# A change to a kernel

A Trainium2 kernel in raw Bass. Each change is traced through the code before it is run; then its result is given, and at the end why.

## The inputs

From the reference program:

~~~python
kernel_name = 'mk_adaln_d2_jaxref_r8_0a8568'
~~~

The reference program's inputs, by name, type and shape:

~~~text
L0_attn_x: float32 [8, 512, 128]
L0_attn_ddlerp_w: float32 [128, 128]
L0_attn_mix_r: float32 [128]
L0_attn_mix_k: float32 [128]
L0_attn_mix_v: float32 [128]
L0_attn_mix_g: float32 [128]
L0_attn_mix_w: float32 [128]
L0_attn_r_w: float32 [128, 128]
L0_attn_k_w: float32 [128, 128]
L0_attn_v_w: float32 [128, 128]
L0_attn_g_w: float32 [128, 128]
L0_attn_w_w: float32 [128, 128]
L0_attn_out_w: float32 [128, 128]
L0_attn_gn_weight: float32 [128]
L0_attn_gn_bias: float32 [128]
L0_ffn_ln_scale: float32 [128]
L0_ffn_ln_bias: float32 [128]
L0_ffn_gate_w: float32 [8, 128]
L0_ffn_Wg: float32 [8, 128, 256]
L0_ffn_Wu: float32 [8, 128, 256]
L0_ffn_Wd: float32 [8, 256, 128]
L0_ffn_sWg: float32 [128, 256]
L0_ffn_sWu: float32 [128, 256]
L0_ffn_sWd: float32 [256, 128]
L0_c: float32 [8, 128]
L0_wmod: float32 [128, 768]
L1_attn_pos_emb: float32 [1024, 128]
L1_attn_global_memory: float32 [1, 64, 128]
L1_attn_conv_w: float32 [128, 128, 4]
L1_attn_conv_b: float32 [128]
L1_attn_gate_w: float32 [256, 128]
L1_attn_gate_b: float32 [128]
L1_attn_out_w: float32 [128, 128]
L1_attn_out_b: float32 [128]
L1_ffn_Wgate: float32 [128, 8]
L1_ffn_bgate: float32 [8]
L1_ffn_W1: float32 [8, 128, 256]
L1_ffn_b1: float32 [8, 256]
L1_ffn_W2: float32 [8, 128, 256]
L1_ffn_b2: float32 [8, 256]
L1_ffn_Wg: float32 [8, 256, 256]
L1_ffn_bg: float32 [8, 256]
L1_ffn_Wl: float32 [8, 256, 256]
L1_ffn_bl: float32 [8, 256]
L1_ffn_W3: float32 [8, 256, 128]
L1_ffn_b3: float32 [8, 128]
L1_c: float32 [8, 128]
L1_wmod: float32 [128, 768]
~~~

## The kernel

This version passes the check below. Parts that the changes do not touch are left out, as marked.

~~~python
from contextlib import ExitStack
import concourse.bass as bass
from concourse import mybir
F32 = mybir.dt.float32
I32 = mybir.dt.int32
U32 = mybir.dt.uint32
ALU = mybir.AluOpType
ACT = mybir.ActivationFunctionType
AX = mybir.AxisListType.X
P = 128
NB, T = 8, 512
NT = T // P
H, DH = 16, 8
E, F = 8, 256
FC = F // P
# ... lines 16 to 18 left out
NHG = H // HG
CAP = NB * T + P
MAXB = 2 * NB * T // P + E
YPAD = 2 * NB * T
ROW = P + 2
HB = 4
PASSES = MAXB // (2 * HB)
L1 = PASSES * 2 * HB
# ... lines 27 to 31 left out
C_ID, C_CEN, C_AVG, C_ONE, C_TRI, C_HEAD, C_IOTA = 0, P, 2 * P, 3 * P, 4 * P, 5 * P, 5 * P + H
C_BASE = C_IOTA + E
C_DST = C_BASE + E
C_BLK = C_DST + 2 * NT
NC = C_BLK + MAXB
W_DD, W_R, W_K, W_V, W_G, W_W, W_O = range(7)
M_GA, M_SB, M_CB, M_GB = range(4)
def build(nc, io):
    nc.disable_value_cache = True
    with ExitStack() as ctx:
        def sb(name, shape, dt=F32):
            return ctx.enter_context(nc.sbuf_tensor(name, shape, dt))
        def sem(name):
            return ctx.enter_context(nc.semaphore(name))
        bank = [ctx.enter_context(nc.psum_tensor(f"bank{i}", [P, 512], F32)) for i in range(8)]
        consts = sb("consts", [P, NC])
        ident, center, avg = consts[:, C_ID:C_ID + P], consts[:, C_CEN:C_CEN + P], consts[:, C_AVG:C_AVG + P]
# ... lines 49 to 52 left out
        b12 = sb("b12", [P, E, 2 * F])
# ... lines 54 to 57 left out
        mrow = sb("mrow", [P, 4, P])
# ... lines 59 to 65 left out
        w0uv = sb("w0uv", [P, E, 2 * F])
        w0d = sb("w0d", [P, E, FC, P])
        w12 = sb("w12", [P, E, 2 * F])
        wgl = sb("wgl", [P, E, FC, 2 * F])
        w1d = sb("w1d", [P, E, FC, P])
        bgl = w0uv
        b3 = w0d[:, 0:4, :, :].rearrange("p a c n -> p (a c) n")
# ... lines 73 to 80 left out
        X = x[:, :, :]
        xh = sb("xh", [P, NT, P])
        hh = sb("hh", [P, 2, T])
        acc, h2T = hh[:, 0, :].rearrange("p (t d) -> p t d", t=NT), hh[:, 1, :]
        pay = sb("pay", [P, 2, NT, ROW])
# ... lines 86 to 95 left out
        oT = w0d_rows[:, 2, :]
# ... lines 97 to 104 left out
        region = sb("region", [P, H, T])
        xm = [region[:, 8 * i:8 * i + 8, :].rearrange("p a (c k) -> p (a c) k", k=2 * P) for i in range(2)]
        yin = rows[:, 6:8, :].rearrange("p a n -> p (a n)").rearrange("p (t k d) -> p t k d", t=NT, k=2)
        mods = region[0:NB, 0:4, :].rearrange("b (l x) n -> b l x n", l=2)[:, :, 0, :].rearrange("b l (k d) -> b l k d", k=4)
# ... lines 109 to 111 left out
        kv, st, rS, pr = (region[:, 2 * i:2 * i + 2, :] for i in range(4))
        late = wgl[:, :, :, :].rearrange("p e c n -> p (e c) n")
        xrs, xvs = (xr, late[:, 0, :]), (xv, late[:, 1, :])
        kSs, decs = (kS, late[:, 2, :]), (dec, late[:, 3, :])
        gss = (gs, late[:, 4, :])
        sq, accS = late[:, 5, :], late[:, 6, :]
        xa, xha, xd, on = (late[:, i, :].rearrange("p (t d) -> p t d", t=NT) for i in range(7, 11))
# ... lines 119 to 125 stand in the diff
        bT = rows[:, 8:10, :].rearrange("p a (c n) -> p (a c) n", c=2)
        bO = rows[:, 10:12, :].rearrange("p a (c n) -> p (a c) n", c=2)
        bG = region[:, 0:2, :].rearrange("p a (c n) -> p (a c) n", c=2)
        bY = region[:, 2:4, :].rearrange("p h (k d) -> p h k d", k=HB)
        bYb = region[:, 4, :].rearrange("p (k d) -> p k d", k=HB)
        gnr = sb("gnr", [P, 3, NT * H])
        owg = sb("owg", [P, P])
        obg = sb("obg", [1, P])
        lg = sb("lg", [P, NT, E])
        srt, ex = sb("srt", [P, NT, E]), sb("ex", [P, NT, E])
        idx = sb("idx", [P, NT, E], U32)
# ... lines 137 to 149 left out
        tab = sb("tab", [1, 2, MAXB], I32)
        padrow = sb("padrow", [1, E], I32)
        vaug = [sb(f"vaug{i}", [P, NT, H, DH + 1]) for i in range(2)]
        gaug = [sb(f"gaug{i}", [P, H, DH + 1]) for i in range(2)]
        eG = hh[:, :, :].rearrange("p a (h k) -> p a h k", h=HG)
        eL = sb("eL", [P, 2, HG, P])[:, :, :, :]
        eS = (eG, eL)
        mx = sb("mx", [P, 4, HG])
        pvn = y1[:, 0:2 * P].rearrange("p (s h c) -> p s h c", s=2, h=H)
        rec = sb("rec", [P, 2, H])
# ... lines 160 to 173 stand in the diff
                assert name in names, name
                self[name] = sem(name)
                return self[name]
        S = Semaphores()
# ... lines 178 to 180 left out
        def bc(ap, n, axis):
            ap = ap.unsqueeze(axis)
            shape = list(ap.shape)
            shape[axis] = n
            return ap.to_broadcast(shape)
        loads = [(consts[:, :], io["consts"]), (vecs[:, :], io["vecs"]), (cT[:, :, :], io["cT"]),
                 (wmod[:, :, :], io["wmod"]), (wa0[:, :, :], io["wa0"]), (gate0[:, :], io["gate0"]),
                 (gatec[:, 1, :], io["gate1"]), (rbias[:, 1, :], io["bgate"].partition_broadcast(P)),
                 (wsh[:, :], io["wsh"]), (wshd[:, :, :], io["wshd"]), (w0uv[:, :, :], io["w0uv"]),
                 (w0d[:, :, :, :], io["w0d"]),
                 (posT[:, :], io["posT"]), (convw[:, :, :], io["convw"]), (gtT[:, G:2 * G], io["gmT"]),
# ... lines 192 to 201 stand in the diff
        SCALE = float(DH) ** -0.5
        NU = NT * 2 * NHG
        STEP_OF, total_steps = {}, 0
# ... lines 205 to 211 left out
        def attention_rows(eng, front, step):
            front(0, 0)
            step(0, 0, True, False, True)
            with eng.Fori(0, NB // 2 - 1) as g:
                step(g * 2 + 1, 1, True, True, True)
# ... lines 217 to 222 stand in the diff
            step(0, 0, True, False, True, False)
            step(1, 1, True, True, True, False)
            step(2, 0, True, True, True, True)
            with eng.Fori(1, NB // 2 - 1) as g:
                step(g * 2 + 1, 1, True, True, True, True)
                step(g * 2 + 2, 0, True, True, True, True)
            step(NB - 1, 1, True, True, False, True)
            step(NB, 0, False, True, False, True)
# ... lines 231 to 236 stand in the diff
                sp.dma_start(dst, src).then_inc(S["load_w"], 16)
            sp.wait_ge(S["mod_done"], MOD_STEPS)
            sp.dma_start(io["mods"].rearrange("l b n -> b l n"), mods.rearrange("b l k d -> b l (k d)")).then_inc(S["mod_st"], 16)
            sp.wait_ge(S["mod_st"], 16)
# ... lines 241 to 263 stand in the diff
                sp.dma_start(xa, one(xsrc, b).squeeze(0)).then_inc(S["load_a"], 16)
            def front(b, p):
                load_a(b)
            def step(i, p, units, prev, nxt, prev2):
                if nxt:
                    sp.wait_ge(S["a_xh1"], i * NT + NT)
                    settled(sp)
                    load_a(i + 1)
                if prev2:
                    sp.dma_start(xd, one(xres, i - 2).squeeze(0)).then_inc(S["load_d"], 16)
                    sp.dma_start(mgd, one(io["mods"][0, :, M_GB * P:(M_GB + 1) * P], i - 2).squeeze(0).partition_broadcast(P)).then_inc(S["load_d"], 16)
                if prev:
                    sp.dma_start(X, one(xsrc, i - 1).squeeze(0)).then_inc(S["load_b0"], 16)
                    sp.dma_start(mrow[:, :, :].rearrange("p k d -> p (k d)"),
                                 one(io["mods"][0, :, :], i - 1).squeeze(0).partition_broadcast(P)).then_inc(S["load_b0"], 16)
                if prev2:
                    sp.wait_ge(S["b_x"], (i - 2) * 2 + 2)
                    settled(sp)
                    sp.dma_start(one(xres, i - 2).squeeze(0), xd).then_inc(S["st_x0"], 16)
                    sp.wait_ge(S["st_x0"], (i - 2) * 16 + 16)
                    settled(sp)
                if prev:
                    sp.wait_ge(S["a_h2"], (i - 1) * 2 + 2)
                    settled(sp)
                    sp.dma_start(one(xres, i - 1).squeeze(0), X).then_inc(S["st_a"], 16)
                    sp.wait_ge(S["st_a"], (i - 1) * 16 + 16)
# ... lines 290 to 298 stand in the diff
                sp.dma_start(mgb, one(io["mods"][0, :, M_GB * P:(M_GB + 1) * P], b).squeeze(0).partition_broadcast(P)).then_inc(S["load_f"], 16)
            def store_front(b):
                sp.wait_ge(S["c_x0"], b * 3 + 3)
                settled(sp)
                sp.dma_start(one(xres, b).squeeze(0), xf).then_inc(S["st_xf"], 16)
                sp.wait_ge(S["st_xf"], b * 16 + 16)
                settled(sp)
# ... lines 306 to 308 left out
            def step(i, p, units, prev, nxt):
# ... lines 310 to 313 left out
                if prev:
                    sp.dma_start(X, one(xres, i - 1).squeeze(0)).then_inc(S["load_k"], 16)
                    sp.dma_start(mrow[:, :, :].rearrange("p k d -> p (k d)"),
                                 one(io["mods"][1, :, :], i - 1).squeeze(0).partition_broadcast(P)).then_inc(S["load_k"], 16)
                if nxt:
                    store_front(i + 1)
                if prev:
                    sp.wait_ge(S["c_h2"], (i - 1) * 2 + 2)
                    settled(sp)
                    sp.dma_start(one(xres, i - 1).squeeze(0), X).then_inc(S["st_x1"], 16)
                    sp.wait_ge(S["st_x1"], (i - 1) * 16 + 16)
# ... lines 325 to 344 stand in the diff
            V = nc.vector
            def ln_stats(src, s, b, stats=stats, mv=mv):
                for t in range(NT):
                    V.bn_stats(stats[:, t, :], src[:, t, :]).then_inc(S[s], 1)
                v.wait_ge(S[s], b * 8 + 4)
                settled(v)
# ... lines 351 to 353 left out
            def router(layer, b, eps, half):
# ... lines 355 to 367 left out
                v.wait_ge(S["a_lg" if layer == 0 else "c_lg"], b + 1)
                if layer == 0:
                    v.wait_ge(S["a_rs3"], 2 * b + 2)
                    link(V.tensor_tensor(lg[:, :, :], ps, bc(rstd[:, :], E, 2), ALU.mult))
                    link(V.tensor_tensor(lg[:, :, :], lg[:, :, :], bc(rbias[:, 0, :], NT, 1), ALU.add))
                else:
                    link(V.tensor_tensor(lg[:, :, :], ps, bc(rbias[:, 1, :], NT, 1), ALU.add))
                settled(v)
                for t in range(NT):
                    link(V.max(srt[:, t, :], lg[:, t, :]), wait=t == NT - 1)
# ... lines 378 to 391 stand in the diff
                link(V.tensor_scalar(rsm[:, 1, :], rsm[:, 1, :], 1.0, None, ALU.add))
                link(V.reciprocal(rsm[:, 2, :], rsm[:, 1, :]))
                link(V.tensor_tensor(rsm[:, 3, :], rsm[:, 2, :], ex[:, :, 1], ALU.mult))
                link(V.tensor_copy(pay[:, :, :, P].rearrange("p k t -> p k t"), rsm[:, 2:4, :]))
            def place(layer, b):
                s = S["q_f"]
                n = [0]
                def link(ins):
                    n[0] += 1
                    ins.then_inc(s, 1)
                    v.wait_ge(s, (b + layer * NB) * Q_STEPS + n[0])
# ... lines 403 to 413 left out
                link(V.tensor_reduce(slotf[:, :, :].rearrange("p k t -> p (k t)"), oh[:, :, :, :].rearrange("p k t e -> p (k t) e"),
                                     axis=AX, op=ALU.add))
# ... lines 416 to 420 left out
            def tables(layer):
# ... lines 422 to 427 left out
                blk = consts[0:1, C_BLK:C_BLK + MAXB]
# ... lines 429 to 448 left out
            def experts(l):
                def m(x):
                    return S["m_" + x]
                def first(h):
                    for k in range(HB):
                        n = g * 2 * HB + h * HB + k
                        if l == 1:
                            v.wait_ge(m("up"), n + 1)
                            V.tensor_tensor(bS[:, k, :], bank[k][:, :], b12[:, bass.ds(ex_of[h][k], 1), :].squeeze(1), ALU.add).then_inc(m("s"), 1)
                            v.wait_ge(m("s"), n - L1 + 1)
                            V.tensor_tensor(bZ[:, k, :], bS[:, k, 0:F], bS[:, k, F:2 * F], ALU.mult).then_inc(m("z"), 1)
                        else:
                            v.wait_ge(m("g"), n + 1)
                            V.tensor_tensor(bZ[:, k, :], bG[:, k, :], bank[k][:, F:2 * F], ALU.mult).then_inc(m("z"), 1)
                def second(h):
                    for k in range(HB + 1):
                        n = g * 2 * HB + h * HB + k
                        if k < HB:
                            v.wait_ge(m("dn"), n - L1 + 1)
                            V.tensor_tensor(bS[:, k, :], bank[k][:, :], bgl[:, bass.ds(ex_of[h][k], 1), :].squeeze(1), ALU.add).then_inc(m("s2"), 1)
# ... lines 469 to 471 left out
                def last(h):
                    for k in range(HB):
                        n = g * 2 * HB + h * HB + k
                        v.wait_ge(m("out"), g * 2 * HB + (h + 1) * HB)
# ... lines 476 to 497 stand in the diff
                V.tensor_tensor(y, y, bc(gate, NT, 1), ALU.mult).then_inc(S[sem_], 1)
                v.wait_ge(S[sem_], 3 * b + 2)
                V.tensor_tensor(X, X, y, ALU.add).then_inc(S[sem_], 1)
                v.wait_ge(S[sem_], 3 * b + 3)
# ... lines 502 to 510 left out
            for i, w in enumerate((W_R, W_V)):
                for j in range(DH):
                    src = wa0[:, w, :].rearrange("p (h c) -> p h c", c=DH)[:, :, j]
# ... lines 514 to 564 left out
            def gate(b, p):
                v.wait_ge(S["a_tg"], b + 1)
                V.scalar_tensor_tensor(out=gss[p], in0=tg, scalar=1.0, in1=bank[2][:, :], op0=ALU.add,
                                       op1=ALU.mult).then_inc(S["a_gs"], 1)
# ... lines 569 to 608 left out
                V.tensor_tensor(h2, xh[:, :, :], bc(mrow[:, M_CB, :], NT, 1), ALU.mult).then_inc(S["a_h2"], 1)
                v.wait_ge(S["a_h2"], 2 * b + 1)
                V.tensor_tensor(h2, h2, bc(mrow[:, M_SB, :], NT, 1), ALU.add).then_inc(S["a_h2"], 1)
# ... lines 612 to 615 left out
                V.tensor_tensor(a_sb[:, c, :], s_sb[:, c, :], bank[(1, 5)[c]][:, :], ALU.mult).then_inc(S["b_a"], 1)
# ... lines 617 to 622 left out
                V.tensor_tensor(xd, xd, acc, ALU.add).then_inc(S["b_x"], 1)
# ... lines 624 to 688 left out
            def unit_max(b, u):
                src = (u // NHG) % 2
# ... lines 691 to 697 left out
            def less_max(b, u, first):
                src = (u // NHG) % 2
# ... lines 700 to 702 left out
                last = max(w for w in range(-NU, u) if (w % NU // NHG) % 2 == src and w % 2 == u % 2)
# ... lines 704 to 780 left out
            V.memset(eL, 0.0).then_inc(S["prep_v"], 1)
            v.wait_ge(S["prep_v"], 31)
# ... lines 783 to 793 stand in the diff
            def ln_scale(s_stats, s_rs, b, veps=veps, mv=mv, rstd=rstd):
                p.wait_ge(S[s_stats], 8 * b + 8)
                settled(p)
# ... lines 797 to 806 left out
            def scatter(l, b, k):
                if k == 0:
                    p.wait_ge(S["a_h2" if l == 0 else "c_h2"], 2 * b + 2)
                    p.wait_ge(S["q_f"], (b + l * NB) * Q_STEPS + Q_STEPS)
                else:
                    p.wait_ge(S["copied"], b + l * NB + 1)
# ... lines 813 to 830 stand in the diff
                ln_scale("a_st1", "a_rs1", b, vepsf, mvf, rstdf)
                normalise("a_xh1", b, xha, xa, mvf, rstdf)
            def decay(b, p_):
                p.wait_ge(S["a_tz"], b + 1)
                settled(p)
                G_.tensor_scalar(decs[p_], decs[p_], 1.0, DECAY, ALU.add, ALU.mult).then_inc(S["a_dec"], 1)
            def received(b, j, first):
# ... lines 838 to 915 left out
        def _(a):
            A = nc.scalar
# ... lines 918 to 961 left out
            def step(i, p, units, prev, nxt, prev2):
                n, b, c, q = i + 1, i - 1, i - 2, 1 - p
                for t in range(TICKS):
# ... lines 965 to 968 left out
                    if nxt:
# ... lines 970 to 976 left out
                            decay(n, q)
                        if t == 13:
# ... lines 979 to 986 stand in the diff
                    if prev:
                        if t == 7:
                            a.wait_ge(S["a_onT"], b + 1)
                            A.activation(y1, bank[5][:, :], ACT.Identity, scale=gnv[:, 0:1], bias=gnv[:, 1:2]).then_inc(S["a_y1"], 1)
                        if t == 14:
                            second_copy(0, b)
                            a.wait_ge(S["a_h2p"], b + 1)
                            A.activation(h2T, bank[5][:, :], ACT.Copy).then_inc(S["a_h2T"], 1)
            recurrent_rows(a, front, step)
            def experts(l):
                def m(x):
                    return S["m_" + x]
                def num(h, k):
# ... lines 1000 to 1006 stand in the diff
                def gate(h, k):
                    if l == 0:
                        a.wait_ge(m("up"), num(h, k) + 1)
                        A.activation(bG[:, k, :], bank[k][:, 0:F], ACT.Silu).then_inc(m("g"), 1)
                    else:
                        a.wait_ge(m("s2"), num(h, k) - L1 + 1)
                        A.activation(bG[:, k, :], bS[:, k, 0:F], ACT.Silu).then_inc(m("g"), 1)
                def weigh(h, k):
                    if l == 0:
                        a.wait_ge(m("out"), num(h, HB - 1) + 1)
                    else:
                        a.wait_ge(m("yb"), num(h, k) - L1 + 2)
                    src = bank[7][:, k * P:(k + 1) * P] if l == 0 else bYb[:, k, :]
# ... lines 1020 to 1058 stand in the diff
                A.activation(xTs[p], bank[2][:, :], ACT.Identity, scale=col(1, 1, b), bias=col(1, 0, b)).then_inc(S["c_hT"], 1)
            def compressed(b):
                a.wait_ge(S["c_conv"], b + 1)
                A.activation(gtT[:, 0:G], bank[2][:, 0:G], ACT.Identity, bias=vec(V_CONVB)).then_inc(S["c_comp"], 1)
            def local_values(b, p):
                a.wait_ge(S["c_va_t"], b + 1)
                A.activation(vaug[p][:, :, :, 0:DH].rearrange("p t h c -> p (t h) c"),
                             bank[2][:, :].rearrange("p (a c) -> p a c", c=DH), ACT.Copy).then_inc(S["c_va"], 1)
            def global_values(b, p):
                a.wait_ge(S["c_gaug_t"], b + 1)
                A.activation(gaug[p][:, :, 0:DH], bank[2][:, 0:P].rearrange("p (h c) -> p h c", c=DH), ACT.Copy).then_inc(S["c_gaug"], 1)
            def exps(b, u):
                src = (u // NHG) % 2
# ... lines 1072 to 1094 left out
            def step(i, p, units, prev, nxt):
                b, q = i - 1, 1 - p
                for u in range(NU):
# ... lines 1098 to 1116 left out
                    if prev:
                        if u == 18:
                            gate_tanh(b)
                        if u == 27:
                            second_copy(1, b)
                        if u == 28:
# ... lines 1123 to 1130 stand in the diff
        def _(t_):
            M = nc.tensor.matmul
            def tile(i):
                return slice(i * P, (i + 1) * P)
            def transposes(out_bank, src):
                for t in range(NT):
                    ins = nc.tensor.transpose(out_bank[:, tile(t)], src[:, t, :], ident)
# ... lines 1138 to 1182 left out
            def gate(b):
                mixed(b, bank[2], W_G, 1, "a_g")
# ... lines 1185 to 1207 left out
            def up(b, c):
                M(bank[(0, 2)[c]][:, :], wsh[:, tile(c)], h2T, start=True, stop=True)
                M(bank[(1, 5)[c]][:, :], wsh[:, F + c * P:F + (c + 1) * P], h2T, start=True, stop=True).then_inc(S["b_uv"], 1)
            def step(i, p, units, prev, nxt, prev2):
                a, b, c, q = i + 1, i - 1, i - 2, 1 - p
                for t in range(TICKS):
# ... lines 1214 to 1249 left out
                    if prev:
# ... lines 1251 to 1253 left out
                        if t == 9:
                            t_.wait_ge(S["a_owg"], b + 1)
                            t_.wait_ge(S["a_y"], b + 1)
                            if prev2:
                                t_.wait_ge(S["b_x"], 2 * c + 1)
                            project(bank[6], y1, 0).then_inc(S["a_proj"], 1)
                        if t == 14:
                            t_.wait_ge(S["a_h2"], 2 * b + 2)
                            transposes(bank[5], h2).then_inc(S["a_h2p"], 1)
            recurrent_rows(t_, front, step)
            def experts(l):
                def m(x):
                    return S["m_" + x]
# ... lines 1267 to 1285 stand in the diff
                    if k >= 2:
                        t_.wait_ge(m(s_free), n - 1)
                    for c in range(FC):
                        ins = nc.tensor.transpose(bank[5 + k % 2][:, tile(c)], src[:, k, tile(c)], ident)
                    ins.then_inc(m(s_out), 1)
                def second(h, k):
                    t_.wait_ge(m("zT"), num(h, k) + 1)
                    for c in range(FC):
                        ins = M(bank[k][:, :], bT[:, k, tile(c)], wgl[:, bass.ds(ex_of[h][k], 1), c, :].squeeze(1), start=c == 0, stop=c == FC - 1)
                    ins.then_inc(m("dn"), 1)
                def out(h, k):
                    t_.wait_ge(m("zT" if l == 0 else "oT"), num(h, k) - l * L1 + 1)
                    if k == 0:
                        t_.wait_ge(m("y" if l == 0 else "yb"), num(h, 0) - l * L1 + 1)
                    w = w0d if l == 0 else w1d
                    for c in range(FC):
# ... lines 1302 to 1330 stand in the diff
                            turn(h, 0, bO, "o", "to", "oT")
                            turn(h, 1, bO, "o", "to", "oT")
                            out(h, 0)
                            turn(h, 2, bO, "o", "to", "oT")
                            out(h, 1)
# ... lines 1336 to 1349 stand in the diff
                transposes(bank[2], xhf).then_inc(S["c_tr"], 1)
            def compress(b, p):
                t_.wait_ge(S["c_xT"], b + 1)
                for k in range(4):
                    ins = M(bank[2][:, 0:G], convw[:, k, :], xTs[p][:, k:4 * G:4], start=k == 0, stop=k == 3)
# ... lines 1355 to 1360 left out
            def global_values(b):
                t_.wait_ge(S["c_va"], b + 1)
                nc.tensor.transpose(bank[2][:, 0:P], gtT[:, :], ident).then_inc(S["c_gaug_t"], 1)
            def scores(b, p, u, first):
                t, src, hg = u // (2 * NHG), (u // NHG) % 2, u % NHG
                last = max(w for w in range(-NU, u) if score_bank(w) == score_bank(u))
# ... lines 1367 to 1378 left out
            def turn(b, u, first):
                src = (u // NHG) % 2
                t_.wait_ge(S["c_exp"], steps(b, u))
                if u >= 2 or not first:
                    t_.wait_ge(S["c_ev"], b * NU + u - 1)
                for h in range(HG):
                    ins = nc.tensor.transpose(bank[3 + u % 2][:, tile(h)], eS[src][:, u % 2, h, :], ident)
                ins.then_inc(S["c_tr2"], 1)
            def values(b, p, u):
                t, src, hg = u // (2 * NHG), (u // NHG) % 2, u % NHG
# ... lines 1389 to 1458 left out
def kernel(**inputs):
# ... lines 1460 to 1464 left out
    ins = {}
# ... lines 1466 to 1486 left out
    pad = np.zeros((2 * E * P, ROW), np.float32)
# ... lines 1488 to 1506 left out
    io = {n: nc.dram_tensor("in_" + n, a.shape, F32, kind="ExternalInput").ap() for n, a in ins.items()}
    io["out"] = nc.dram_tensor("out_x", (NB, T, P), F32, kind="ExternalOutput").ap()
    io["xres"] = nc.dram_tensor("xres", (NB, T, P), F32, kind="Internal").ap()
    io["mods"] = nc.dram_tensor("mods", (2, NB, 4 * P), F32, kind="Internal").ap()
    io["slots"] = nc.dram_tensor("slots", (E * CAP + E * P, ROW), F32, kind="Internal").ap()
    io["y"] = nc.dram_tensor("y", (YPAD + 2 * E * P, P), F32, kind="Internal").ap()
# ... lines 1513 to 1515 left out
~~~

## The check

Each version is built for the chip and then run in the instruction-level simulator with its race detector on. The run must end, and the outputs must be finite and agree with the reference within bounds. A version can fail by a data race, a semaphore race, a deadlock, NaN or inf, wrong values, a read of memory that it has not written, or a refusal by the build. The simulator fills memory that was never written with NaN and refuses most reads of bytes that still belong to an earlier tile.

## Change 1, to the kernel above

~~~diff
--- before.py
+++ after.py
@@ -119,7 +119,8 @@
         mgd = late[:, 11, 0:P]
         s_sb = late[:, 12:14, :]
         a_sb = late[:, 14:16, :]
-        xin = sb("xin", [P, 2, HB, ROW])
+        xins = (sb("xin", [P, 2, HB, ROW])[:, :, :, :],
+                region[:, 5:8, :].rearrange("p a n -> p (a n)")[:, 0:2 * HB * ROW].rearrange("p (h k n) -> p h k n", h=2, k=HB))
         bxT = rows[:, 0:2, :]
         bS = rows[:, 2:6, :]
         bZ = rows[:, 6:8, :].rearrange("p a (c n) -> p (a c) n", c=2)
@@ -160,14 +161,15 @@
         names = ("settled prep_q load_w load_x stored silu_c mod_mm mod_ev mod_done mod_st load_m prep_p prep_v small_mm small_ev "
                  "a_st1 a_rs1 a_xh1 a_tr a_hT a_d a_dd a_t1 a_t2 a_e a_A a_B a_xr a_xv a_k a_kS a_z a_tz a_dec a_g "
                  "a_tg a_gs a_vrep a_rrep a_kv a_scan a_rS a_pr a_acc a_sq a_gn a_on a_onT a_y1 a_owg a_y a_proj a_x "
-                 "a_st2 a_rs2 a_xh2 a_h2 a_st3 a_rs3 a_h2p a_h2T a_lg r0 r0d r0x "
-                 "b_uv b_su b_a b_y b_acc b_x load_xr load_y load_ym c_x0 st_x0 st_x1 st_xf load_f load_k load_a load_b0 load_d st_a a_ac f_x pad load_b "
-                 "m_tab q_m q_p q_f sc0 sc1 pay_free copied "
+                 "a_st2 a_rs2 a_xh2 a_h2 a_st3 a_rs3 a_h2p a_h2T a_lg r0 r_sorted r_exp "
+                 "b_uv b_su b_a b_y b_acc b_x c_x0 st_x0 st_x1 st_xf load_f load_k load_a load_b0 load_d st_a a_ac f_x pad load_b "
+                 "m_tab q_m q_p q_f scattered pay_free copied "
                  "c_st1 c_rs1 c_xh1 c_tr c_hT c_xT c_conv c_comp c_gaug_t c_gaug c_gm c_xm c_va_t c_va "
                  "c_S c_mx c_sub c_exp c_tr2 c_ev c_pv c_rec c_nrm c_ntr c_nev c_gate c_tm c_dl c_mix c_oT c_owg "
                  "c_proj c_x c_st2 c_rs2 c_xh2 c_h2p c_h2T c_lg r1 r1d r1x r1t r1w "
                  "c_h2").split()
-        M_NAMES = "ldA ldB scA scB tin xT up s z tz zT dn s2 g o to oT out yb y".split()
+        M_NAMES = "ld00 ld01 ld10 ld11 sc00 sc01 sc10 sc11 tin xT up s z tz zT dn s2 g o to oT out yb y".split()
+        names += [f"load_y{b}" for b in range(NB // 2)]
         names += ["m_" + n for n in M_NAMES]
         class Semaphores(dict):
             def __missing__(self, name):
@@ -192,10 +194,13 @@
                  (gwT[:, :, :], io["gwT"]), (wo1[:, :], io["wo1"]), (outb[:, :], io["outb"]),
                  (w12[:, :, :], io["w12"]), (w1d[:, :, :, :], io["w1d"]),
                  (io["slots"][E * CAP:E * CAP + E * P, :], io["padrows"][E * P:2 * E * P, :])]
-        late_loads = [(b12[:, :, :], io["b12"]), (bgl[:, :, :], io["bgl"]), (b3, io["b3"])]
+        LOADS_B = 5
         rows_of = lambda ap: ap.rearrange("b (t p) d -> b p t d", p=P)
         xsrc, xres = rows_of(io["x"]), rows_of(io["xres"])
         yres = io["y"][0:YPAD, :].rearrange("(b t p k) d -> b p t k d", b=NB, t=NT, k=2)
+        xall = region[:, NB:2 * NB, :].rearrange("p b (t d) -> p b t d", t=NT)
+        gball = w0d[:, 4:8, :, :].rearrange("p a c n -> p (a c) n")
+        yall = wgl[:, :, :, :].rearrange("p b c (t d) -> p b (c t d)", d=P).rearrange("p b (t k d) -> p b t k d", t=NT, k=2)
         xout = io["out"].rearrange("b (t p) d -> b p t d", p=P)
         SCAT = 2 * NT * 16
         TAB_STEPS, Q_STEPS, MOD_STEPS = 17, 12, 6
@@ -217,6 +222,16 @@
                 step(g * 2 + 2, 0, True, True, True)
             step(NB - 1, 1, True, True, False)
             step(NB, 0, False, True, False)
+        def passes(eng, l, body):
+            with eng.Fori(0, PASSES // 2) as i:
+                body(i * 2 + l * PASSES, i, 0, False)
+                body(i * 2 + (l * PASSES + 1), i, 1, False)
+            body((l + 1) * PASSES - 1, PASSES // 2, 0, True)
+        def uses(l, i, p):
+            return i + l * ((PASSES + 1) // 2 - p)
+        def blk(ap, l, g, h, k):
+            n = (g - l * PASSES) * 2 * HB + h * HB + k
+            return ap[:, n:n + 1] if isinstance(n, int) else ap[:, bass.ds(n, 1)]
         TICKS = 2 * DH
         def recurrent_rows(eng, front, step):
             front(0, 0)
@@ -231,6 +246,9 @@
             step(NB + 1, 1, False, False, False, True)
         def settled(eng):
             eng.sem_inc(S["settled"], 1)
+        def pad_rows(eng, e):
+            r = eng.value_load(padrow[0:1, e:e + 1], min_val=e * CAP, max_val=e * CAP + NB * T)
+            eng.dma_start(io["slots"][bass.ds(r, P), :], io["padrows"][e * P:(e + 1) * P, :]).then_inc(S["pad"], 16)
         @block.sync
         def _(sp):
             for dst, src in loads:
@@ -241,23 +259,34 @@
             def load_mods(l, b):
                 sp.dma_start(mrow[:, :, :].rearrange("p k d -> p (k d)"),
                              io["mods"][l, bass.ds(b, 1), :].squeeze(0).partition_broadcast(P)).then_inc(S["load_m"], 16)
-            def blocks(l):
+            def blocks(l, then=()):
                 sp.wait_ge(S["m_tab"], (l + 1) * TAB_STEPS)
-                sp.wait_ge(S[f"sc{l}"], NB * SCAT)
-                for e in range(E):
-                    r = sp.value_load(padrow[0:1, e:e + 1], min_val=e * CAP, max_val=e * CAP + NB * T)
-                    sp.dma_start(io["slots"][bass.ds(r, P), :], io["padrows"][e * P:(e + 1) * P, :]).then_inc(S["pad"], 16)
+                sp.wait_ge(S["scattered"], (l + 1) * NB * SCAT)
+                for e in range(E // 2):
+                    pad_rows(sp, e)
                 sp.wait_ge(S["pad"], (l + 1) * E * 16)
-                def load_half(h, block_of):
+                def load_half(g, p, h):
                     for k in range(HB):
-                        r = sp.value_load(tab[0:1, 0, block_of(h * HB + k)], min_val=0, max_val=E * CAP + (E - 1) * P)
-                        sp.dma_start(xin[:, h, k, :], io["slots"][bass.ds(r, P), :]).then_inc(S["m_ld" + "AB"[h]], 16)
-                for h in range(2):
-                    load_half(h, lambda i: slice(i, i + 1))
-                with sp.Fori(l * PASSES + 1, (l + 1) * PASSES) as g:
+                        r = sp.value_load(blk(tab[0:1, 0, :], l, g, h, k), min_val=0, max_val=E * CAP + (E - 1) * P)
+                        sp.dma_start(xins[p][:, h, k, :], io["slots"][bass.ds(r, P), :]).then_inc(S[f"m_ld{p}{h}"], 16)
+                def load_next(g, i, p):
                     for h in range(2):
-                        sp.wait_ge(S["m_sc" + "AB"[h]], g * 16 * HB)
-                        load_half(h, lambda i: bass.ds((g - l * PASSES) * 2 * HB + i, 1))
+                        sp.wait_ge(S[f"m_sc{p}{h}"], uses(l, i, p) * 16 * HB)
+                        settled(sp)
+                        load_half(g, p, h)
+                for p in range(2):
+                    for h in range(2):
+                        load_half(l * PASSES + p, p, h)
+                for dst, src in then:
+                    sp.dma_start(dst, src).then_inc(S["load_b"], 16)
+                with sp.Fori(1, PASSES // 2) as i:
+                    load_next(i * 2 + l * PASSES, i, 0)
+                    load_next(i * 2 + (l * PASSES + 1), i, 1)
+                load_next((l + 1) * PASSES - 1, PASSES // 2, 0)
+            def all_scattered(l):
+                for p in range(2):
+                    for h in range(2):
+                        sp.wait_ge(S[f"m_sc{p}{h}"], uses(l + 1, 0, p) * 16 * HB)
             def one(ap, b):
                 return ap[b:b + 1] if isinstance(b, int) else ap[bass.ds(b, 1)]
             def load_a(b):
@@ -290,9 +319,9 @@
                     settled(sp)
             recurrent_rows(sp, front, step)
             sp.dma_start(wgl[:, :, :, :], io["wgl"]).then_inc(S["load_b"], 16)
+            sp.dma_start(b12[:, :, :], io["b12"].partition_broadcast(P)).then_inc(S["load_b"], 16)
             blocks(0)
-            for half in "AB":
-                sp.wait_ge(S["m_sc" + half], PASSES * 16 * HB)
+            all_scattered(0)
             def load_front(b):
                 sp.dma_start(xf, one(xres, b).squeeze(0)).then_inc(S["load_f"], 16)
                 sp.dma_start(yin, one(yres, b).squeeze(0)).then_inc(S["load_f"], 16)
@@ -325,20 +354,16 @@
                     settled(sp)
             attention_rows(sp, front, step)
             sp.wait_ge(S["q_f"], 2 * NB * Q_STEPS)
-            for dst, src in late_loads:
-                sp.dma_start(dst, src.partition_broadcast(P)).then_inc(S["load_b"], 16)
-            blocks(1)
-            for half in "AB":
-                sp.wait_ge(S["m_sc" + half], 2 * PASSES * 16 * HB)
-            sp.sem_inc(S["stored"], 16)
-            with sp.Fori(0, NB) as b:
-                sp.wait_ge(S["stored"], b * 16 + 16)
-                sp.dma_start(X, xres[bass.ds(b, 1), :, :, :].squeeze(0)).then_inc(S["load_xr"], 16)
-                sp.dma_start(yin, yres[bass.ds(b, 1), :, :, :, :].squeeze(0)).then_inc(S["load_y"], 16)
-                load_mods(1, b)
+            blocks(1, [(bgl[:, :, :], io["bgl"].partition_broadcast(P)), (b3, io["b3"].partition_broadcast(P)),
+                       (gball, io["mods"][1, :, M_GB * P:(M_GB + 1) * P].partition_broadcast(P))]
+                      + [(xall[:, b, :, :], xres[b]) for b in range(NB)])
+            all_scattered(1)
+            for b in range(NB):
+                sp.dma_start(yall[:, b, :, :, :], yres[b]).then_inc(S[f"load_y{b // 2}"], 16)
+            for b in range(NB):
                 sp.wait_ge(S["f_x"], b * 3 + 3)
-                sp.dma_start(xout[bass.ds(b, 1), :, :, :].squeeze(0), X).then_inc(S["stored"], 16)
-            sp.wait_ge(S["stored"], NB * 16 + 16)
+                sp.dma_start(xout[b], xall[:, b, :, :]).then_inc(S["stored"], 16)
+            sp.wait_ge(S["stored"], NB * 16)
         Xf = X.rearrange("p t d -> p (t d)")
         @block.vector
         def _(v):
@@ -378,14 +403,14 @@
                 settled(v)
                 for t in range(NT):
                     link(V.max_index(idx[:, t, :], srt[:, t, :], lg[:, t, :]), wait=t == NT - 1)
-                V.tensor_tensor(ex[:, :, :], srt[:, :, :], bc(srt[:, :, 0], E, 2), ALU.subtract).then_inc(S[f"r{layer}d"], 1)
+                V.tensor_tensor(ex[:, :, :], srt[:, :, :], bc(srt[:, :, 0], E, 2), ALU.subtract).then_inc(S["r_sorted"], 1)
                 link(V.tensor_copy(idxf[:, :, :], idx[:, :, :]))
                 for k in range(2):
                     link(V.tensor_tensor(oh[:, k, :, :], bc(iota, NT, 1), bc(idxf[:, :, k], E, 2), ALU.is_equal))
                 V.tensor_tensor(msum[:, :, :], oh[:, 0, :, :], oh[:, 1, :, :], ALU.add).then_inc(S["q_m"], 1)
                 assert n[0] == R_STEPS[layer] - 6, n[0]
             def weights(layer, b, eps, link):
-                v.wait_ge(S[f"r{layer}x"], b + 1)
+                v.wait_ge(S["r_exp"], b + layer * NB + 1)
                 link(V.tensor_reduce(rsm[:, 0, :], ex[:, :, :], axis=AX, op=ALU.add))
                 link(V.scalar_tensor_tensor(out=rsm[:, 1, :], in0=rsm[:, 0, :], scalar=eps, in1=ex[:, :, 1],
                                             op0=ALU.mult, op1=ALU.add))
@@ -476,22 +501,26 @@
                         V.tensor_tensor(bYb[:, k, :], bank[7][:, k * P:(k + 1) * P], b3[:, bass.ds(ex_of[h][k], 1), :].squeeze(1), ALU.add).then_inc(m("yb"), 1)
                 v.wait_ge(m("tab"), (l + 1) * TAB_STEPS)
                 if l == 1:
-                    v.wait_ge(S["load_b"], 16 * len(late_loads) + 16)
+                    v.wait_ge(S["load_b"], 16 * (LOADS_B + NB))
                     v.sem_inc(m("yb"), 1)
-                with v.Fori(l * PASSES, (l + 1) * PASSES) as g:
-                    ex_of = [[v.value_load(tab[0:1, 1, bass.ds((g - l * PASSES) * 2 * HB + h * HB + k, 1)], min_val=0, max_val=E - 1)
-                              for k in range(HB)] for h in range(2)] if l else None
-                    for h in range(2):
-                        if l == 0:
-                            first(h)
-                    if l == 1:
+                def body(g_, i, p, last_):
+                    nonlocal g, ex_of
+                    g = g_
+                    if l == 0:
+                        first(0)
+                        first(1)
+                    else:
+                        ex_of = [[v.value_load(blk(tab[0:1, 1, :], l, g, h, k), min_val=0, max_val=E - 1)
+                                  for k in range(HB)] for h in range(2)]
                         first(0)
                         second(0)
                         first(1)
                         last(0)
                         second(1)
                         last(1)
-            def add_experts(b, sem_, X, gate):
+                g = ex_of = None
+                passes(v, l, body)
+            def add_experts(b, sem_, X, gate, yin=yin):
                 y = yin[:, :, 0, :]
                 V.tensor_tensor(y, y, yin[:, :, 1, :], ALU.add).then_inc(S[sem_], 1)
                 v.wait_ge(S[sem_], 3 * b + 1)
@@ -783,11 +812,9 @@
             attention_rows(v, front, step)
             tables(1)
             experts(1)
-            with v.Fori(0, NB) as b:
-                v.wait_ge(S["load_xr"], 16 * b + 16)
-                v.wait_ge(S["load_y"], 16 * b + 16)
-                v.wait_ge(S["load_m"], 16 * b + 16)
-                add_experts(b, "f_x", X, mrow[:, M_GB, :])
+            for b in range(NB):
+                v.wait_ge(S[f"load_y{b // 2}"], 32)
+                add_experts(b, "f_x", xall[:, b, :, :], gball[:, b, :], yall[:, b, :, :, :])
         @block.gpsimd
         def _(p):
             G_ = nc.gpsimd
@@ -813,18 +840,19 @@
                 settled(p)
                 for t in range(NT):
                     p.indirect_dma_start(io["slots"], bass.IndirectOffsetOnAxis(ap=slot[:, k, t:t + 1], axis=0),
-                                         pay[:, k, t, :], None).then_inc(S[f"sc{l}"], 16)
+                                         pay[:, k, t, :], None).then_inc(S["scattered"], 16)
             def scattered(l, b):
-                p.wait_ge(S[f"sc{l}"], b * SCAT + SCAT)
+                p.wait_ge(S["scattered"], (b + l * NB) * SCAT + SCAT)
                 p.sem_inc(S["pay_free"], 1)
             def results(l):
-                with p.Fori(l * PASSES, (l + 1) * PASSES) as g:
-                    for h, half in enumerate("AB"):
+                def body(g, i, par, last):
+                    for h in range(2):
                         for k in range(HB):
                             p.wait_ge(S["m_y"], g * 2 * HB + h * HB + k + 2)
                             settled(p)
-                            p.indirect_dma_start(io["y"], bass.IndirectOffsetOnAxis(ap=xin[:, h, k, P + 1:P + 2].bitcast(U32), axis=0),
-                                                 bY[:, h, k, :], None).then_inc(S["m_sc" + half], 16)
+                            p.indirect_dma_start(io["y"], bass.IndirectOffsetOnAxis(ap=xins[par][:, h, k, P + 1:P + 2].bitcast(U32), axis=0),
+                                                 bY[:, h, k, :], None).then_inc(S[f"m_sc{par}{h}"], 16)
+                passes(p, l, body)
             p.wait_ge(S["mod_done"], MOD_STEPS)
             p.sem_inc(S["pay_free"], 1)
             def norm_first(b):
@@ -979,8 +1007,8 @@
                             gate_tanh(n)
                     if prev2:
                         if t == 1:
-                            a.wait_ge(S["r0d"], c + 1)
-                            A.activation(ex[:, :, :], ex[:, :, :], ACT.Exp).then_inc(S["r0x"], 1)
+                            a.wait_ge(S["r_sorted"], c + 1)
+                            A.activation(ex[:, :, :], ex[:, :, :], ACT.Exp).then_inc(S["r_exp"], 1)
                             for k in range(FC):
                                 a.wait_ge(S["b_uv"], c * FC + k + 1)
                                 A.activation(s_sb[:, k, :], bank[(0, 2)[k]][:, :], ACT.Silu).then_inc(S["b_su"], 1)
@@ -1000,7 +1028,7 @@
                     return g * 2 * HB + h * HB + k
                 def inputs_T(h):
                     a.wait_ge(m("tin"), 2 * g + h + 1)
-                    A.activation(bxT[:, h, :], bank[4][:, :], ACT.Copy).then_inc(m("xT"), 1)
+                    A.activation(bxT[:, h % 2, :], bank[4][:, :], ACT.Copy).then_inc(m("xT"), 1)
                 def turned(h, k, s_in, s_out):
                     a.wait_ge(m(s_in), num(h, k) + 1 - (L1 if s_in == "to" else 0))
                     A.activation(bT[:, k, :], bank[5 + k % 2][:, 0:2 * P], ACT.Copy).then_inc(m(s_out), 1)
@@ -1020,39 +1048,56 @@
                     A.activation(bY[:, h, k, :], src, ACT.Copy, scale=xin[:, h, k, P:P + 1]).then_inc(m("y"), 1)
                 if l == 0:
                     a.sem_inc(m("y"), 1)
-                with a.Fori(l * PASSES, (l + 1) * PASSES) as g:
+                def gates(*hk):
+                    for h, k in hk:
+                        gate(h, k)
+                def weighs(h):
+                    for k in range(HB):
+                        weigh(h, k)
+                def z_T(*hk):
+                    for h, k in hk:
+                        turned(h, k, "tz", "zT")
+                def body(g_, i_, p, last):
+                    nonlocal g, xin
+                    g, xin = g_, xins[p]
                     if l == 0:
-                        for h in range(2):
-                            inputs_T(h)
-                            for k in range(HB):
-                                gate(h, k)
-                                if k >= 2:
-                                    turned(h, k - 2, "tz", "zT")
-                            for k in range(HB - 2, HB):
-                                turned(h, k, "tz", "zT")
-                            for k in range(HB):
-                                weigh(h, k)
+                        gates((0, 0), (0, 1), (0, 2), (0, 3))
+                        inputs_T(1)
+                        z_T((0, 0), (0, 1), (0, 2))
+                        gate(1, 0)
+                        z_T((0, 3))
+                        gates((1, 1), (1, 2), (1, 3))
+                        weighs(0)
+                        if not last:
+                            inputs_T(2)
+                        z_T((1, 0), (1, 1), (1, 2), (1, 3))
+                        weighs(1)
                     else:
                         def middle(h):
-                            turned(h, 0, "tz", "zT")
-                            turned(h, 1, "tz", "zT")
+                            z_T((h, 0), (h, 1))
                             gate(h, 0)
-                            turned(h, 2, "tz", "zT")
+                            z_T((h, 2))
                             gate(h, 1)
-                            turned(h, 3, "tz", "zT")
-                            gate(h, 2)
-                            gate(h, 3)
+                            z_T((h, 3))
+                            gates((h, 2), (h, 3))
                         def end(h):
                             for k in range(HB):
                                 turned(h, k, "to", "oT")
-                            for k in range(HB):
-                                weigh(h, k)
-                        inputs_T(0)
+                            weighs(h)
                         inputs_T(1)
                         middle(0)
                         end(0)
                         middle(1)
+                        if not last:
+                            inputs_T(2)
                         end(1)
+                a.wait_ge(S["m_tab"], (l + 1) * TAB_STEPS)
+                a.wait_ge(S["scattered"], (l + 1) * NB * SCAT)
+                for e in range(E // 2, E):
+                    pad_rows(a, e)
+                g, xin = l * PASSES, None
+                inputs_T(0)
+                passes(a, l, body)
             experts(0)
             def modulate_front(b, p):
                 a.wait_ge(S["c_tr"], b + 1)
@@ -1123,8 +1168,8 @@
                             a.wait_ge(S["c_h2p"], b + 1)
                             A.activation(h2T1, bank[2][:, :], ACT.Copy).then_inc(S["c_h2T"], 1)
                         if u == 30:
-                            a.wait_ge(S["r1d"], b + 1)
-                            A.activation(ex[:, :, :], ex[:, :, :], ACT.Exp).then_inc(S["r1x"], 1)
+                            a.wait_ge(S["r_sorted"], b + NB + 1)
+                            A.activation(ex[:, :, :], ex[:, :, :], ACT.Exp).then_inc(S["r_exp"], 1)
             attention_rows(a, front, step)
             experts(1)
         @block.tensor
@@ -1267,19 +1312,22 @@
                 def num(h, k):
                     return g * 2 * HB + h * HB + k
                 def inputs_T(h):
-                    t_.wait_ge(m(("ldA", "ldB")[h]), (g + 1) * 16 * HB)
+                    q = par ^ (h // 2)
+                    x_ = xins[q]
+                    t_.wait_ge(m(f"ld{q}{h % 2}"), (uses(l, i + (h // 2) * par, q) + 1) * 16 * HB)
                     for k in range(HB):
-                        ins = nc.tensor.transpose(bank[4][:, tile(k)], xin[:, h, k, 0:P], ident)
+                        ins = nc.tensor.transpose(bank[4][:, tile(k)], x_[:, h % 2, k, 0:P], ident)
                     ins.then_inc(m("tin"), 1)
-                def up(h):
-                    t_.wait_ge(m("xT"), 2 * g + h + 1)
-                    for k in range(HB):
-                        w = (w0uv if l == 0 else w12)[:, bass.ds(ex_of[h][k], 1), :].squeeze(1)
-                        if h and l == 0:
-                            t_.wait_ge(m("z"), num(h, k) - HB + 1)
-                        if h and l == 1:
-                            t_.wait_ge(m("s2"), num(h, k) - L1 - HB + 1)
-                        M(bank[k][:, :], bxT[:, h, tile(k)], w, start=True, stop=True).then_inc(m("up"), 1)
+                def up(h, k):
+                    if k == 0:
+                        ex_of[h] = [t_.value_load(blk(tab[0:1, 1, :], l, g, h, k), min_val=0, max_val=E - 1) for k in range(HB)]
+                        t_.wait_ge(m("xT"), 2 * g + h + 1)
+                    w = (w0uv if l == 0 else w12)[:, bass.ds(ex_of[h][k], 1), :].squeeze(1)
+                    if h and l == 0:
+                        t_.wait_ge(m("z"), num(h, k) - HB + 1)
+                    if h and l == 1:
+                        t_.wait_ge(m("s2"), num(h, k) - L1 - HB + 1)
+                    M(bank[k][:, :], bxT[:, h, tile(k)], w, start=True, stop=True).then_inc(m("up"), 1)
                 def turn(h, k, src, s_in, s_out, s_free):
                     n = num(h, k) - (L1 if s_in == "o" else 0)
                     t_.wait_ge(m(s_in), n + 1)
@@ -1302,29 +1350,45 @@
                         ins = M(bank[7][:, tile(k)], bT[:, k, tile(c)], w[:, bass.ds(ex_of[h][k], 1), c, :].squeeze(1), start=c == 0, stop=c == FC - 1)
                     ins.then_inc(m("out"), 1)
                 t_.wait_ge(S["m_tab"], (l + 1) * TAB_STEPS)
-                with t_.Fori(l * PASSES, (l + 1) * PASSES) as g:
-                    ex_of = [[t_.value_load(tab[0:1, 1, bass.ds((g - l * PASSES) * 2 * HB + h * HB + k, 1)], min_val=0, max_val=E - 1)
-                              for k in range(HB)] for h in range(2)]
+                def ups(h):
+                    for k in range(HB):
+                        up(h, k)
+                def z_turn(*hk):
+                    for h, k in hk:
+                        turn(h, k, bZ, "z", "tz", "zT")
+                def body(g_, i_, p, last):
+                    nonlocal g, i, par
+                    g, i, par = g_, i_, p
                     if l == 0:
-                        for h in range(2):
-                            inputs_T(h)
-                            up(h)
-                            turn(h, 0, bZ, "z", "tz", "zT")
-                            turn(h, 1, bZ, "z", "tz", "zT")
-                            out(h, 0)
-                            turn(h, 2, bZ, "z", "tz", "zT")
-                            out(h, 1)
-                            turn(h, 3, bZ, "z", "tz", "zT")
-                            out(h, 2)
-                            out(h, 3)
+                        ups(0)
+                        inputs_T(1)
+                        z_turn((0, 0), (0, 1))
+                        out(0, 0)
+                        z_turn((0, 2))
+                        up(1, 0)
+                        out(0, 1)
+                        z_turn((0, 3))
+                        up(1, 1)
+                        out(0, 2)
+                        up(1, 2)
+                        out(0, 3)
+                        up(1, 3)
+                        if not last:
+                            inputs_T(2)
+                        z_turn((1, 0), (1, 1))
+                        out(1, 0)
+                        z_turn((1, 2))
+                        out(1, 1)
+                        z_turn((1, 3))
+                        out(1, 2)
+                        out(1, 3)
                     else:
                         def middle(h):
-                            turn(h, 0, bZ, "z", "tz", "zT")
-                            turn(h, 1, bZ, "z", "tz", "zT")
+                            z_turn((h, 0), (h, 1))
                             second(h, 0)
-                            turn(h, 2, bZ, "z", "tz", "zT")
+                            z_turn((h, 2))
                             second(h, 1)
-                            turn(h, 3, bZ, "z", "tz", "zT")
+                            z_turn((h, 3))
                             second(h, 2)
                             second(h, 3)
                         def end(h):
@@ -1336,14 +1400,18 @@
                             turn(h, 3, bO, "o", "to", "oT")
                             out(h, 2)
                             out(h, 3)
-                        inputs_T(0)
-                        up(0)
+                        ups(0)
                         inputs_T(1)
                         middle(0)
-                        up(1)
+                        ups(1)
                         end(0)
                         middle(1)
+                        if not last:
+                            inputs_T(2)
                         end(1)
+                g, i, par, ex_of = l * PASSES, 0, 0, [None, None]
+                inputs_T(0)
+                passes(t_, l, body)
             experts(0)
             def front_T(b):
                 t_.wait_ge(S["c_xh1"], 4 * b + 4)
~~~

### Trace

1. Hunks in order.
   - `xin` becomes `xins`: an SBUF tensor plus a view of `region[:, 5:8]`.
   - Names: `ldA/ldB/scA/scB` become `ld00..ld11` and `sc00..sc11`. `sc0/sc1` merge into `scattered`, the `r*d`/`r*x` pairs into `r_sorted`/`r_exp`, and `load_y0..3` are new.
   - `late_loads` goes. `LOADS_B`, `xall` (region rows 8 to 15), `gball` (`w0d[:, 4:8]`) and `yall` (`wgl`) come.
   - Helpers `passes`, `uses`, `blk`, `pad_rows`.
   - Sync: half the pad rows, double-buffered loads, `then` loads, `all_scattered`, an unrolled tail.
   - Vector: router semaphores, `experts` through `passes`, an unrolled tail.
   - GpSimd: `scattered` and `results` by parity.
   - Scalar: bxT index `h % 2`, reordered `body`, the other half of the pad rows.
   - Tensor: `inputs_T(2)` prefetch, `up(h, k)`, interleaved layer 0 order.

2. Constants. MAXB = 2\*8\*512/128 + 8 = 72, PASSES = 9, L1 = 72. `passes` gives g = 0..7 in four trips of two and g = 8 with i = 4, p = 0. Parity 0 has 5 uses a layer and parity 1 has 4. `uses` adds `l * ((PASSES + 1) // 2 - p)`, which is 5 or 4, so the counts carry into layer 1.

3. Do the load counts meet the waits? Each `load_half` adds 4\*16 = 64. Tensor waits `(uses(...) + 1) * 16 * HB`: g = 0 waits ld00 at 64; the prefetch of g = 1 waits ld10 at 64; from par = 1, i = 0, the prefetch of g = 2 waits ld00 at (1+1)\*64 = 128. Sync loads g = 2 after `m_sc00` reaches 64. Last: g = 8 waits 5\*64 = 320 on ld00, while Sync waits `m_sc00` at 4\*64 = 256. These agree.

4. Sizes. `xins[1]` needs 2\*4\*130 = 1040 of 1536 floats. `yall` needs 8\*4\*2\*128 = 8192, the size of `wgl`. `gball` is 8\*128 floats of `w0d[:, 4:8]`, disjoint from `b3`. `xall` starts at region row 8, above bG, bY, bYb (rows 0 to 4) and `xins[1]` (rows 5 to 7).

5. `load_b`: wgl, b12, bgl, b3, gball make 5, plus 8 rows of `xall`, so 16\*13 equals `16 * (LOADS_B + NB)`. The wait takes the full total, which is how the Trainium skill says DMA completion must be counted. Each `load_y` receives two DMAs and is awaited at 32. `pad` receives 4+4 DMAs a layer and is awaited at 128 and 256.

6. The earlier b12 load: could other data live in b12 then? Lines 54 to 57 are left out; the printed lines show only `first(h)` with `l == 1` reading it.

7. Layer 0 Tensor order, bank 4. `inputs_T(1)` follows `ups(0)`, which waited `xT` at 2g+1. `inputs_T(2)` follows `up(1, 0)`, which waited 2g+2. The tin total is 1 + 8\*2 + 1 = 18, and layer 1 begins with the wait for 19. Bank 4 is freed each time.

8. Banks 0 to 3, bZ, bG, bT. `up(1, k)` waits for z of (0, k), and `turn(0, k)` stands before `up(1, k)` for every k. As the Trainium skill states that matmuls start and complete in program order, the later bZ write (behind `g`, behind `up`) follows the turn. `out(0, 3)` precedes `z_turn((1, 0)...)`, so bT and banks 5/6 are free. Bank 7: `out(1, 0)` waits `y` at num(1, 0)+1, which with the extra increment means `weighs(0)` is done.

9. Deadlock? Scalar does gates (0,\*), copies xT, zT 00 to 02, gate (1,0), zT 03. Tensor's `out(0, 2)` needs zT 02, before gate (1,0). `out(0, 3)` needs zT 03, behind gate (1,0), whose `up(1, 0)` is already issued. `weighs(0)` needs `out(0, 3)`, issued before `inputs_T(2)`. The prefetch needs the scatter of pass g-1, whose y values come from finished outs. No cycle appears.

10. bY is still one buffer indexed by half and k: `bY = region[:, 2:4, :]...`, with no parity. Scalar writes `A.activation(bY[:, h, k, :], ...)` in each pass. GpSimd scatters from the same `bY[:, h, k, :]` with `.then_inc(S[f"m_sc{par}{h}"], 16)`. What keeps the write of pass g behind the DMA read of pass g-1?
    - Before: the load of pass g waited `m_scA/B` at `g * 16 * HB`, so every `ld`, `tin`, `xT`, `up`, `out` and weigh of pass g followed the scatter of g-1.
    - After: the load of pass g waits only for the previous use of its own parity, pass g-2.

11. Run it for g = 0 and 1. Pass 0 weighs (0,0) into `bY[:, 0, 0, :]`, and GpSimd issues its DMA with sc00. Both input buffers for g = 0 and 1 are loaded with no `m_sc` wait. In pass 1, `ups(0)`, `gates`, `out(0, *)` and `weighs(0)` depend on ld10, ld11, xT, z, zT, out and y only. `weigh` is wholly printed: its waits are `m("out")` or `m("yb")`. Thus `bY[:, 0, 0, :]` is overwritten with no wait for sc00 to reach 64.

12. Does the prefetch restore an order? In pass 1, `inputs_T(2)` waits ld00 at 128, behind sc00 at 64. But Scalar runs `weighs(0)` before its `inputs_T(2)`, and Tensor issues `out(0, 3)` before it too, so half 0 gains nothing. `weighs(1)` comes after, but that chain waits for sc00, while half 1 is read by DMAs counted on sc01. Half 1 is not ordered either.

13. Could another wait close it? `m_y` makes GpSimd wait for Scalar, the opposite direction. Only Sync waits on the new `m_sc` names in the printed code, and a left-out use of the old names would trip `assert name in names`. GpSimd's issue does not complete the DMA: the Trainium skill says the full completion semaphore is what tells that a DMA has finished. Hence the write after read is open, in both layers: in layer 1 `weighs` stands in `end(0)` before `inputs_T(2)`, with the same gap.

14. Tail. `yall` is loaded after `all_scattered(1)`, with wgl's matmul reads before it through out, y and scatter. `f_x` is waited at 3b+3 before each store, and stores total 8\*16, matching `NB * 16`. This part is ordered.

15. Weighing: counts, shapes and the pipeline order hold. The remaining fault is the single-buffered bY, whose only guard was the reload wait on the previous pass's scatter, now moved back to the scatter of pass g-2. Timing may leave the values intact, since a whole pass lies between, but nothing orders the accesses. The forecast is a data race on bY between Scalar's write and the scatter DMA's read, first met in pass 1 of layer 0.

Verdict before the run: it fails with a data race (chance of passing: 8 in 100).

### Result

The version failed with a data race.

~~~text
RaceCondition: Single-core race (core 0)
WRITE(region) without proper synchronization with prior op READ(region) that updates m_sc00 to 16, but this WRITE only waited on m_sc00 >= 0. The prior op is SDMA packets on SWDGE queue 0 (qPoolDynamic) engines 0,1,2,3,4,5,6,7,8,9,10,11,12,13,14,15 (#64 on engine 0).
Prior Instruction I-12123 :  PL DMACopy out=[dt.float32@y_set:[[128, 10240], [1, 128]]] in=[dt.float32@region_set+1024:[[8192, 128], [1, 128]], dt.uint32@xin_set+129:[[1040, 128], [1, 1]], R[Pool_last_index_12121]] queue=qPoolDynamic mode=Copy oob_is_err=True cce_op=AluOpType.bypass single_packet=False ant_dge_precooked=False  update:S[m_sc00]+=16
Current Instruction I-14482 : ACT Activation wait:S[m_out]>=R[Activation_tmp_14479] out=[dt.float32@region_set+1024:[[8192, 128], [1, 128]]] in=[dt.float32@bank7_set:[[512, 128], [1, 128]], 0, dt.float32@region_set+2688:[[8192, 128], [1, 1]], 0] func=ActivationFunctionType.Copy  update:S[m_y]++1
~~~

## Trying a fix

Steps 10 to 13 found this: `I-14482` is Scalar's `weigh` writing `bY[:, 0, 0, :]` (region offset 1024), `I-12123` the scatter still reading it, counted on `m_sc00`. Scalar must wait, for both halves, until the previous pass's scatters, counted under the other parity, are complete.

~~~diff
--- before.py
+++ after.py
@@ -1053,4 +1053,5 @@
                         gate(h, k)
                 def weighs(h):
+                    a.wait_ge(m(f"sc{1 - par}{h}"), (uses(l, i, 1 - par) + par) * 16 * HB)
                     for k in range(HB):
                         weigh(h, k)
@@ -1059,6 +1060,6 @@
                         turned(h, k, "tz", "zT")
                 def body(g_, i_, p, last):
-                    nonlocal g, xin
-                    g, xin = g_, xins[p]
+                    nonlocal g, xin, i, par
+                    g, xin, i, par = g_, xins[p], i_, p
                     if l == 0:
                         gates((0, 0), (0, 1), (0, 2), (0, 3))
@@ -1096,5 +1097,5 @@
                 for e in range(E // 2, E):
                     pad_rows(a, e)
-                g, xin = l * PASSES, None
+                g, xin, i, par = l * PASSES, None, 0, 0
                 inputs_T(0)
                 passes(a, l, body)
~~~

Parity 1 waits for i + 1 uses of parity 0, parity 0 for i uses of parity 1, plus 5 or 4 in layer 1; each use adds 64. The next increment of the awaited semaphore needs a later `m_y` from Scalar, so no semaphore race or cycle should follow. Both input buffers stay in flight. The main risk is a second fault further on, such as the early b12 load over bytes that left-out lines use during attention. Chance of passing: 77 in 100.

The patched version passed the check.

The run confirms that the race is gone in both layers as simulated; the patched version was not run on a chip. The patch cures the fault and gives up overlap between one pass's scatter and the next pass's weighing of the same half. A second `bY` picked by parity would keep it. "the previous pass's scatters, counted under the other parity" fails at layer 1's first pass: both are parity 0, and `all_scattered(0)` orders them.

## Why change 1 failed

The rule, from the Trainium skill's page on DMA, is that a DMA's completion semaphore shows it finished only at its full count, so a compute engine's write over the DMA's source, with nothing else to order the two, must be ordered after that count. Before the change, `sp.wait_ge(S["m_sc" + "AB"[h]], g * 16 * HB)` held each reload, and so each weigh, behind the previous pass's scatter. A chip has no such order either, so a late scatter could send pass 1's rows to pass 0's indices; how often is not run.

The trace in hindsight. The forecast was right, and by the right cause. Steps 10 and 11 decided it, and the message names the pair of accesses that they name.

Step 11 is false in its words: "depend on ld10, ld11, xT, z, zT, out and y only" omits the printed waits on `tin`, `up`, `g` and `tz`; none of them carries a scatter count. Step 10's "pass g-2" does not hold for the loads of layer 1's first two passes, which `all_scattered(0)` puts behind every scatter of layer 0.

Step 12's half 1 hazard and step 13's layer 1 hazard are not named by the message. The patched version closes both by its wait for each half in both layers, but no run tested either alone. Step 6 rested on left-out lines; the patched version keeps that early b12 load and passes, which settles it for the simulator only.

To carry over. When input buffers are doubled so that loads run a pass further ahead, check each output buffer that stayed single: the old reload wait on a scatter's semaphore may have been the only thing ordering the next write after that scatter's read.
